# A change to a kernel

A Trainium2 kernel in raw Bass. Each change is traced through the code before it is run; then its result is given, and at the end why.

## The inputs

The reference program's inputs, by name, type and shape:

~~~text
x: float32 [3327, 256]
adj: float32 [3327, 3327]
L0_gnn_W: float32 [512, 256]
L0_gnn_a_w: float32 [256]
L0_gnn_a_b: float32 []
L0_gnn_fc_w: float32 [256, 256]
L0_gnn_fc_b: float32 [256]
L0_ffn_router_w: float32 [64, 256]
L0_ffn_w1: float32 [1024, 256]
L0_ffn_b1: float32 [1024]
L0_ffn_w2: float32 [256, 1024]
L0_ffn_b2: float32 [256]
L1_gnn_W_neigh: float32 [256, 256]
L1_gnn_b_neigh: float32 [256]
L1_gnn_W_self: float32 [256, 256]
L1_gnn_b_self: float32 [256]
L1_ffn_Wg: float32 [256, 8]
L1_ffn_bg: float32 [8]
L1_ffn_W1: float32 [8, 256, 1024]
L1_ffn_b1: float32 [8, 1024]
L1_ffn_W2: float32 [8, 512, 256]
L1_ffn_b2: float32 [8, 256]
~~~

## The kernel

This version passes the check below. Parts that the changes do not touch are left out, as marked.

~~~python
from contextlib import ExitStack
import concourse.bass as bass
from concourse import mybir
ALU = mybir.AluOpType
ACT = mybir.ActivationFunctionType
AX_X = mybir.AxisListType.X
F32 = mybir.dt.float32
F16 = mybir.dt.float16
BF16 = mybir.dt.bfloat16
F8 = mybir.dt.float8e4
I32 = mybir.dt.int32
ds = bass.ds
P = 128
N = 3327
T = -(-N // P)
NP = T * P
D = 256
KD = D // P
# ... lines 19 to 25 left out
def wait(eng, sem, value):
    if not (isinstance(value, int) and value <= 0):
        eng.wait_ge(sem, value)
# ... lines 29 to 50 left out
def settled(eng, passed, *waits):
    for sem, count in waits:
        wait(eng, sem, count)
    eng.sem_inc(passed, 1)
class RowNorm:
    def __init__(self, nc, ctx, make, name, stats):
        sb = lambda n: ctx.enter_context(nc.sbuf_tensor(f"{name}_{n}", [P, T], F32))
        self.nc, self.stats = nc, stats
        self.sum, self.mean, self.gap, self.gap2, self.m2, self.var_in, self.var, self.std, self.rstd = (
            sb(n) for n in ("sum", "mean", "gap", "gap2", "m2", "var_in", "var", "std", "rstd"))
# ... lines 61 to 66 left out
        step = Chain(dve, self.chain)
# ... lines 68 to 71 left out
        step.count = 3
# ... lines 73 to 76 left out
        step.count = 6
# ... lines 78 to 82 left out
    def normalise(self, h, rows, t):
        return self.nc.vector.tensor_scalar(h, rows, self.mean[:, ds(t, 1)], self.rstd[:, ds(t, 1)],
                                            ALU.subtract, ALU.mult)
class Chain:
    def __init__(self, eng, sem):
        self.eng, self.sem, self.count = eng, sem, 0
# ... lines 89 to 92 left out
def attention_scores(nc, t, dram):
    with ExitStack() as ctx:
        sb = lambda n, s, d=F32: ctx.enter_context(nc.sbuf_tensor(n, s, d))
        sem = semaphores(nc, ctx)
        X, H, S1, S2row, ident = t["X"], t["H"], t["S1"], t["S2row"], t["ident"]
# ... lines 98 to 100 left out
        ones = sb("ones", [P, P])
# ... lines 102 to 111 left out
        w_in, h_done, stats_done = sem("aw_in"), sem("a_h"), sem("a_stats")
# ... lines 113 to 115 left out
        block = ctx.enter_context(nc.Block())
# ... lines 117 to 119 left out
        def _(sp):
            for n, (a, b) in enumerate(XG):
                sp.dma_start(X[:, a:b, :], xv[:, a:b, :]).then_inc(x_in[n], 16)
            sp.dma_start(WT[:, :, :], dram["WT"].rearrange("(k p) n -> p k n", p=P)).then_inc(w_in, 16)
            sp.dma_start(awb[:, :, :], dram["awb"]).then_inc(w_in, 16)
            sp.dma_start(ab[:, :], dram["ab"]).then_inc(w_in, 16)
            sp.dma_start(ident[:, :], dram["ident"]).then_inc(w_in, 16)
            for n in range(len(XG)):
                sp.wait_ge(x_in[n], 16)
            sp.wait_ge(w_in, 64)
        @block.tensor
        def _(pe):
            pe.wait_ge(w_in, 64)
            for k in range(KD):
                mm = nc.tensor.matmul(psU[:, :], awb[:, k, :], WT[:, k, :], start=(k == 0), stop=(k == KD - 1))
            mm.then_inc(u_done, 1)
            pe.wait_ge(ones_set, 1)
            for n, (a, b) in enumerate(chunks):
                pe.wait_ge(diag_done, b)
                wait(pe, row_copied, n - 1)
                nc.tensor.matmul(psR[:, n % 2, 0:(b - a) * P], ones[:, :],
                                 diag[:, a:b, :].rearrange("p t j -> p (t j)"),
                                 start=True, stop=True).then_inc(row_done, 1)
        @block.scalar
        def _(act):
            act.wait_ge(u_done, 1)
            nc.scalar.copy(U[:, :], psU[:, :]).then_inc(u_copied, 1)
            norm.deviation(act)
            def tile_pair(i):
                for u in range(2):
                    act.wait_ge(h_done, i + u + 1)
                    nc.scalar.activation(H[:, i + u, 0:D], h[u][:, :], ACT.Copy, scale=H_SCALE).then_inc(hi_done, 1)
            pairs(act, tile_pair)
            for n, (a, b) in enumerate(chunks):
                act.wait_ge(row_done, n + 1)
                nc.scalar.copy(S2row[:, a * P:b * P], psR[:, n % 2, 0:(b - a) * P]).then_inc(row_copied, 1)
        @block.vector
        def _(dve):
            nc.vector.memset(ones[:, :], 1.0).then_inc(ones_set, 1)
            for n, (a, b) in enumerate(XG):
                dve.wait_ge(x_in[n], 16)
                for i in range(a, b):
                    nc.vector.bn_stats(t["stats"][:, i, :], X[:, i, :]).then_inc(stats_done, 1)
# ... lines 163 to 165 left out
            dve.wait_ge(w_in, 64)
            def tile_pair(i):
                for u in range(2):
                    wait(dve, s_done, 2 * (i + u) - 2)
                    wait(dve, lo_done, i + u - 1)
                    norm.normalise(h[u][:, :], X[:, i + u, :], i + u).then_inc(h_done, 1)
# ... lines 172 to 178 left out
                for u in range(2):
                    dve.wait_ge(hi_done, i + u + 1)
                    nc.vector.scalar_tensor_tensor(H[:, i + u, D:2 * D], h[u][:, :], H_SCALE, H[:, i + u, 0:D],
                                                   ALU.mult, ALU.subtract).then_inc(lo_done, 1)
# ... lines 183 to 191 left out
def graph_attention(nc, t, dram):
    with ExitStack() as ctx:
        sb = lambda n, s, d=F32: ctx.enter_context(nc.sbuf_tensor(n, s, d))
        sem = semaphores(nc, ctx)
        X, H, S1, S2row, ident, stats = t["X"], t["H"], t["S1"], t["S2row"], t["ident"], t["stats"]
# ... lines 197 to 216 left out
        ps = lambda n, s: ctx.enter_context(nc.psum_tensor(n, s, F32))
        psT = [ps(f"psT{u}", [P, 8 * P]) for u in range(2)]
# ... lines 219 to 226 stand in the diff
        straight_ready, sloped_ready = sem("b_straight"), sem("b_sloped")
        probs_ready, turned, hi_ready, lo_ready = (sem("b_probs"), sem("b_turned"),
# ... lines 229 to 232 left out
        block = ctx.enter_context(nc.Block())
        adjv = dram["adj"].rearrange("(t p) j -> t p j", p=P)
        slots = dram["slot_rows"].rearrange("(t s p) d -> t p s d", p=P, s=E1)
        FIRST, LAST, TOTAL = 4, T - 4, T + 3
        def live(t):
            return not isinstance(t, int) or 0 <= t < T
        @block.sync
        def _(sp):
            sp.dma_start(fcw[:, :, :], dram["fcw"].rearrange("(k p) n -> p k n", p=P)).then_inc(w_in, 16)
            sp.dma_start(fcb[:, :], dram["fcb"]).then_inc(w_in, 16)
            def load(t, u):
# ... lines 244 to 251 stand in the diff
            sp.wait_ge(zeroed, 16 * T)
        @block.gpsimd
        def _(pool):
            pool.wait_ge(w_in, 32)
            with pool.Fori(0, T) as i:
                nc.gpsimd.tensor_tensor(X[:, i, :], X[:, i, :], fcb[:, :], ALU.add).then_inc(biased, 1)
        @block.scalar
        def _(act):
# ... lines 260 to 297 left out
            act.wait_ge(pad_set, 4)
# ... lines 299 to 303 left out
            steps(act, iteration, FIRST, LAST, TOTAL)
# ... lines 305 to 311 stand in the diff
                settled(dve, mask_waits, (mask_ready, t + 1), (probs_ready, t - 1))
                nc.vector.tensor_tensor_reduce(score[u][:, 0:N], S2row[:, 0:N], bias[u][:, 0:N], 1.0, -2 * FAR,
                                               ALU.subtract, ALU.max, rowmax[u][:, :]).then_inc(masked_ready, 1)
            def shift(t, u):
                dve.wait_ge(masked_ready, t + 1)
                nc.vector.tensor_tensor(shifted[u][:, :], rowmax[u][:, :], S1[:, ds(t, 1)],
# ... lines 318 to 322 left out
            def exp_biases(t, u):
                dve.wait_ge(small, 2 * t + 2)
                nc.vector.tensor_tensor(straight[u][:, :], S1[:, ds(t, 1)], leaky[u][:, :],
                                        ALU.subtract).then_inc(shift_ready, 1)
                nc.vector.scalar_tensor_tensor(sloped[u][:, :], S1[:, ds(t, 1)], ALPHA, leaky[u][:, :], ALU.mult,
                                               ALU.subtract).then_inc(shift_ready, 1)
# ... lines 329 to 332 left out
            def lo(t, u, g):
                a, b = TG[g]
                dve.wait_ge(hi_ready, NG * t + g + 1)
                nc.vector.scalar_tensor_tensor(PTlo[u][:, a * P:b * P], psT[g % 2][:, 0:(b - a) * P], P_SCALE,
                                               PThi[u][:, a * P:b * P], ALU.mult, ALU.subtract).then_inc(lo_ready, 1)
            def invert_total(t, u):
                dve.wait_ge(probs_ready, t + 1)
                nc.vector.reciprocal(rtotal[:, ds(t, 1)], total[u][:, :]).then_inc(scale_ready, 1)
# ... lines 341 to 350 left out
            def add_projection(t):
                dve.wait_ge(biased, t + 1)
                dve.wait_ge(fc_ready, t + 1)
                nc.vector.tensor_tensor(X[:, t, :], psF[:, 0:D], X[:, t, :], ALU.add).then_inc(x_ready, 1)
            def row_stats(t):
                dve.wait_ge(x_ready, t + 1)
                nc.vector.bn_stats(stats[:, t, :], X[:, t, :]).then_inc(stats_done, 1)
# ... lines 358 to 392 left out
            dve.wait_ge(w_in, 32)
            steps(dve, iteration, FIRST, LAST, TOTAL)
        @block.tensor
        def _(pe):
            def turn(t, u, g):
# ... lines 398 to 401 left out
                wait(pe, lo_ready, NG * t + g - 1)
# ... lines 403 to 450 left out
def normalised_projection(nc, t, name, w_dram, width, out, bias=None, HT=None, H=None, after=None):
    with ExitStack() as ctx:
        make = semaphores(nc, ctx)
        sem = lambda n: make(f"{name}_{n}")
        X, ident = t["X"], t["ident"]
# ... lines 456 to 459 left out
        hT = [ctx.enter_context(nc.sbuf_tensor(f"{name}_hT{u}", [P, KD, P], F32)) for u in range(2)]
        psT = [ctx.enter_context(nc.psum_tensor(f"{name}_psT{u}", [P, 512], F32)) for u in range(2)]
        psO = [ctx.enter_context(nc.psum_tensor(f"{name}_psO{u}", [P, 512], F32)) for u in range(2)]
        w_in, turned, hT_ready, copied, projected, out_ready = (sem("w"), sem("turned"), sem("hT"), sem("copied"),
                                                                sem("projected"), sem("out"))
        hi_ready, lo_ready, bias_ready = sem("hi"), sem("lo"), sem("bias")
        if bias is not None:
            bias_sb = ctx.enter_context(nc.sbuf_tensor(name + "_bias", [P, 2, width], F32))
        block = ctx.enter_context(nc.Block())
        loads = 1 + len(bias or ())
        @block.sync
        def _(sp):
            sp.dma_start(W[:, :, :], w_dram.rearrange("(k p) n -> p k n", p=P)).then_inc(w_in, 16)
            if bias is not None:
                for n, b in enumerate(bias):
                    sp.dma_start(bias_sb[:, n, :], b).then_inc(w_in, 16)
            if after is not None:
                after(sp)
            sp.wait_ge(w_in, 16 * loads)
        @block.scalar
        def _(act):
            def tile_pair(i):
                for u in range(2):
                    if H is not None:
                        act.wait_ge(h_done, i + u + 1)
                        nc.scalar.activation(H[:, i + u, 0:D], h[u][:, :], ACT.Copy,
                                             scale=H_SCALE).then_inc(hi_ready, 1)
                    act.wait_ge(turned, i + u + 1)
                    wait(act, projected, i + u - 1)
                    nc.scalar.copy(hT[u][:, :, :].rearrange("p k n -> p (k n)"), psT[u][:, 0:D]).then_inc(hT_ready, 1)
                    if HT is not None:
                        nc.scalar.copy(HT[:, :, ds((i + u) * P, P)],
                                       psT[u][:, 0:D].rearrange("p (k n) -> p k n", k=KD)).then_inc(copied, 1)
            norm.deviation(act)
            pairs(act, tile_pair)
        @block.tensor
        def _(pe):
            def turn(t, u):
                pe.wait_ge(h_done, t + 1)
                wait(pe, copied if HT is not None else hT_ready, t - 1)
                for k in range(KD):
                    mm = nc.tensor.transpose(psT[u][:, k * P:(k + 1) * P], h[u][:, k * P:(k + 1) * P], ident[:, :])
                mm.then_inc(turned, 1)
            def iteration(t, u):
                if not isinstance(t, int) or t + 1 < T:
                    turn(t + 1, 1 - u)
                pe.wait_ge(hT_ready, t + 1)
                wait(pe, out_ready, t - 1)
                for k in range(KD):
                    mm = nc.tensor.matmul(psO[u][:, 0:width], hT[u][:, k, :], W[:, k, :], start=(k == 0),
                                          stop=(k == KD - 1))
                mm.then_inc(projected, 1)
            turn(0, 0)
            pe.wait_ge(w_in, 16 * loads)
            steps(pe, iteration, 2, T - 2, T)
        @block.vector
        def _(dve):
            def normalise(t, u):
                wait(dve, turned, t - 1)
                if H is not None:
                    wait(dve, lo_ready, t - 1)
                norm.normalise(h[u][:, :], X[:, t, :], t).then_inc(h_done, 1)
# ... lines 522 to 548 left out
class TopTwo:
    def __init__(self, nc, ctx, name, E):
        sb = lambda n, s, d=F32: ctx.enter_context(nc.sbuf_tensor(f"{name}_{n}", s, d))
        self.nc, self.E = nc, E
        self.descending = sb("descending", [P, E])
# ... lines 554 to 556 left out
        self.best = [sb(f"best{k}", [P, T]) for k in range(2)]
        self.one_hot = [sb(f"one_hot{k}", [P, T, E]) for k in range(2)]
    def steps(self, step, logits):
        nc, E, v = self.nc, self.E, self.nc.vector
        full = [P, T, E]
        for k in range(2):
            src = logits if k == 0 else self.rest
# ... lines 564 to 580 left out
E1 = 8
F1 = 512
KF = F1 // P
NS = (2 * NP - E1) // P + E1
SLOT_TILES = E1 * T
# ... lines 586 to 588 left out
def capacity_ffn(nc, t, dram):
    with ExitStack() as ctx:
        sb = lambda n, s, d=F32: ctx.enter_context(nc.sbuf_tensor(n, s, d))
        sem = semaphores(nc, ctx)
        X, HT, L = t["X"], t["HT"], t["L0"]
# ... lines 594 to 601 left out
        before = sb("before", [P, T, E0])
        sums = [sb(f"sums{k}", [P, T, E0]) for k in range(2)]
        tri = sb("tri", [P, P], F16)
        ones = sb("ones16", [P, P], F16)
        z, rz, e2, gate, held = (sb(n, [P, T]) for n in ("z", "rz", "e2", "gate", "held"))
        share = [sb(f"share{k}", [P, T]) for k in range(2)]
# ... lines 608 to 611 left out
        w1_in, w_in, r_in = sem("c_w1"), sem("c_w"), sem("c_r")
        hidden, active, y_done, y_copied = sem("c_hidden"), sem("c_active"), sem("c_y"), sem("c_ycp")
        chain, chosen_ready, counted, before_ready, exp_in, exp_out = (sem("c_chain"), sem("c_chosen"), sem("c_counted"),
                                                               sem("c_before"), sem("c_expin"), sem("c_expout"))
# ... lines 616 to 627 left out
        block = ctx.enter_context(nc.Block())
        W = T * E0 // RC
        @block.sync
        def _(sp):
            sp.dma_start(top.descending[:, :], dram["desc0"]).then_inc(r_in, 16)
            sp.dma_start(w1[:, :, :], dram["w1T"].rearrange("(k p) n -> p k n", p=P)).then_inc(w1_in, 16)
            sp.dma_start(b1[:, :], dram["b1c"]).then_inc(w1_in, 16)
            sp.dma_start(tri[:, :], dram["tri"]).then_inc(r_in, 16)
            sp.dma_start(ones[:, :], dram["ones"]).then_inc(r_in, 16)
            sp.dma_start(w2[:, :, :], dram["w2T"].rearrange("(k p) n -> p k n", p=P)).then_inc(w_in, 16)
            sp.dma_start(b2[:, :], dram["b2"]).then_inc(w_in, 16)
            def weights(e, u):
                if not isinstance(e, int) or e < E1:
                    wait(sp, parts_ready, e - 1)
                    sp.dma_start(stage[u][:, :], dram["eW1"][:, ds(e, 1), :].rearrange("p e n -> p (e n)")
                                 ).then_inc(stage_in[u], 16)
                if not isinstance(e, int) or e > 0:
                    sp.wait_ge(parts_ready, e)
                    sp.dma_start(dram["w1_parts"][:, ds(e - 1, 1), :].rearrange("p e n -> p (e n)"),
                                 parts[1 - u][:, :, :, :].rearrange("p k h n -> p (k h n)")
                                 ).then_inc(parts_stored[1 - u], 16)
            steps(sp, weights, 2, E1, E1 + 1)
            sp.wait_ge(r_in, 48)
            sp.wait_ge(w_in, 32)
            for u in range(2):
                sp.wait_ge(parts_stored[u], 8 * E1)
        @block.gpsimd
        def _(pool):
            def share_peak(e, u):
                settled(pool, peak_waits, (peak_ready, e + 1))
                pool.dma_start(dram["peaks"][ds(e, 1), :].rearrange("e p -> p e"), peak[u][:, :]).then_inc(peak_out, 16)
                settled(pool, peak_waits, (peak_out, 16 * (e + 1)))
                pool.dma_start(peaks[u][:, :], dram["peaks"][ds(e, 1), :].to_broadcast([P, P])).then_inc(peak_in[u], 16)
            steps(pool, share_peak, 2, E1, E1)
        @block.tensor
        def _(pe):
# ... lines 664 to 707 left out
        def _(act):
            def iteration(c, u):
                for m in range(MF):
                    act.wait_ge(hidden, MF * c + (m // 2 + 1) * 2)
                    if m == 0:
                        wait(act, y_done, 2 * (c - 1))
                    nc.scalar.activation(G[u][:, m, :], psH[m // 2 % 2][:, (m % 2) * CH:(m % 2 + 1) * CH], ACT.Gelu,
                                         bias=b1[:, m:m + 1]).then_inc(active, 1)
            def take(c):
                for s in range(2):
                    act.wait_ge(y_done, 2 * c + s + 1)
                    nc.scalar.copy(Y[:, c * 2 + s, :], psY[s][:, 0:D]).then_inc(y_copied, 1)
            act.wait_ge(w1_in, 32)
            iteration(0, 0)
            iteration(1, 1)
            take(0)
            act.wait_ge(exp_in, 1)
            nc.scalar.activation(top.rest[:, :, :], top.rest[:, :, :], ACT.Exp).then_inc(exp_out, 1)
            act.wait_ge(exp_in, 2)
            nc.scalar.activation(e2[:, :], held[:, :], ACT.Exp).then_inc(exp_out, 1)
            with act.Fori(2, NCH - 2, 2) as c:
                for u in range(2):
                    iteration(c + u, u)
                    take(c + u - 1)
            iteration(NCH - 1, (NCH - 1) % 2)
            take(NCH - 2)
            take(NCH - 1)
        @block.vector
        def _(dve):
            v = nc.vector
            step = Chain(dve, chain)
            full = [P, T, E0]
# ... lines 740 to 743 left out
            v.tensor_tensor(top.rest[:, :, :], L[:, :, :], wide(top.best[0][:, :], full),
                            ALU.subtract).then_inc(exp_in, 1)
            v.tensor_tensor(held[:, :], top.best[1][:, :], top.best[0][:, :], ALU.subtract).then_inc(exp_in, 1)
# ... lines 747 to 750 left out
            def split(e, u):
                dve.wait_ge(peak_in[u], 8 * (e - u) + 16)
                v.tensor_reduce(top_peak[:, :], peaks[u][:, :], AX_X, ALU.max).then_inc(scaled, 1)
# ... lines 754 to 764 left out
                rows = stage[u][:, :].rearrange("p (k n) -> p k n", k=KD)
                v.tensor_scalar(parts[u][:, :, 0, :], rows, w_scale[:, :], None, ALU.mult).then_inc(parts_hi, 1)
                dve.wait_ge(parts_hi, e + 1)
                v.scalar_tensor_tensor(parts[u][:, :, 1, :], rows, w_scale[:, :], parts[u][:, :, 0, :], ALU.mult,
                                       ALU.subtract).then_inc(parts_ready, 1)
# ... lines 770 to 797 left out
            def residual(i):
# ... lines 799 to 804 left out
                v.bn_stats(t["stats"][:, i, :], X[:, i, :]).then_inc(stats_done, 1)
            dve.wait_ge(w_in, 32)
# ... lines 807 to 822 left out
def mean_aggregation(nc, t, dram):
    with ExitStack() as ctx:
        sb = lambda n, s, d=F32: ctx.enter_context(nc.sbuf_tensor(n, s, d))
        sem = semaphores(nc, ctx)
        X, H, own, ident = t["X"], t["H"], t["own"], t["ident"]
# ... lines 828 to 833 left out
        agg = [sb(f"mean{u}", [P, D]) for u in range(2)]
        aggT = [sb(f"meanT{u}", [P, KD, P]) for u in range(2)]
        out = [sb(f"summed{u}", [P, D]) for u in range(2)]
        one_hot, best, slot_f, running = t["one_hot"], t["best"], t["slot_f"], t["running"]
        row_stats = [sb(f"row_stats{u}", [P, 6]) for u in range(2)]
        moments = sb("moments", [P, 2, 2])
        eps, std = sb("eps", [P, 1]), sb("std", [P, 2])
# ... lines 841 to 847 stand in the diff
        rank = sb("rank", [P, 2])
        placed = sb("placed", [P, 2, 2, E1])
        chosen = sb("chosen1", [P, 2, E1], F16)
        tri, ones = sb("tri1", [P, P], F16), t["ones"]
        slot_i = sb("slot_i", [P, 2, 2], I32)
# ... lines 853 to 858 left out
        w_in, half_ready, ones_set = sem("d_w"), sem("d_half"), sem("d_ones")
# ... lines 860 to 864 left out
        h_ready, h_turned, hT_ready, logits_done = sem("d_h"), sem("d_h_turned"), sem("d_hT"), sem("d_logits")
        logits_taken, chain, chosen_ready, counted = (sem("d_taken"), sem("d_chain"), sem("d_chosen"), sem("d_counted"))
        placed_ready = sem("d_placed")
        counts_taken, rows_ready, scatter_waits, scattered = (sem("d_counts_taken"), sem("d_rows"),
                                                              sem("d_scatter_waits"), sem("d_scattered"))
        block = ctx.enter_context(nc.Block())
        adjv = dram["adjT"]
        FIRST, LAST, TOTAL = 6, T, T + 6
        def live(t):
            return not isinstance(t, int) or 0 <= t < T
        @block.sync
# ... lines 876 to 882 stand in the diff
                    if not (isinstance(i, int) and i + u < 2):
                        wait(sp, half_ready, i + u - 1)
                        sp.dma_start(adjf[u][:, :], adjv[i + u, :, :]).then_inc(adj_in[u], 16)
                if with_weights:
                    flat = t["W1"][:, :, :, :, :].rearrange("p e k h n -> p (e k h n)")
                    part = KD * 2 * 2 * F1
                    sp.dma_start(flat[:, ds(i * (part // 2), part)],
                                 dram["w1_parts"].rearrange("p e n -> p (e n)")[:, ds(i * (part // 2), part)]
                                 ).then_inc(W1_in, 16)
            load_pair(0, True)
            with sp.Fori(2, 2 * E1 - 1, 2) as i:
# ... lines 894 to 900 stand in the diff
            def half(t, u):
# ... lines 902 to 927 left out
        def _(pe):
# ... lines 929 to 951 left out
            def turn_rows(i):
                pe.wait_ge(h_ready, i + 2)
# ... lines 954 to 976 left out
            def body(i):
# ... lines 978 to 989 left out
                if live(i - 4):
# ... lines 991 to 997 stand in the diff
        def _(dve):
            v = nc.vector
# ... lines 1000 to 1006 stand in the diff
                dve.wait_ge(deg_ready, t + 1)
# ... lines 1008 to 1012 left out
            def residual(t, u):
                dve.wait_ge(proj_ready, t + 1)
                wait(dve, x_ready, t - 1)
                v.tensor_tensor(out[u][:, :], psF[u][:, 0:D], own[:, t, :], ALU.add).then_inc(out_ready, 1)
# ... lines 1017 to 1023 stand in the diff
                    settled(dve, moment_waits, (x_ready, i + u + 1), (moments_ready, i))
                    v.bn_stats(row_stats[u][:, :], X[:, i + u, :]).then_inc(stats_done, 1)
                for u in range(2):
                    settled(dve, moment_waits, (stats_done, i + u + 1), (rstd_ready, 2 * i))
                    v.bn_aggr(moments[:, u, :], row_stats[u][:, :]).then_inc(moments_ready, 1)
                dve.wait_ge(moments_ready, i + 2)
                v.tensor_copy(mean[:, ds(i, 2)], moments[:, :, 0]).then_inc(rstd_ready, 2)
                dve.wait_ge(std_ready, i + 2)
                v.reciprocal(rstd[:, ds(i, 2)], std[:, :]).then_inc(rstd_ready, 2)
# ... lines 1033 to 1039 stand in the diff
                done = [0]
                def step(instruction):
                    done[0] += 1
                    instruction.then_inc(chain, 1)
                    dve.wait_ge(chain, at + done[0])
                pair = [P, 2, E1]
                dve.wait_ge(logits_done, i + 2)
                v.tensor_tensor(logits[:, :, :].rearrange("p u e -> p (u e)"), psR[:, 0:2 * E1],
                                bg[:, :, :].rearrange("p u e -> p (u e)"), ALU.add).then_inc(logits_taken, 2)
                dve.wait_ge(logits_taken, i + 2)
                for k in range(2):
                    src = (logits, rest)[k]
# ... lines 1052 to 1066 left out
                v.tensor_tensor(chosen[:, :, :], one_hot[:, 0, ds(i, 2), :], one_hot[:, 1, ds(i, 2), :],
                                ALU.add).then_inc(chosen_ready, 1)
# ... lines 1069 to 1075 stand in the diff
                v.tensor_tensor(running[:, :], running[:, :], chosen[:, 0, :], ALU.add).then_inc(placed_ready, 1)
                dve.wait_ge(placed_ready, 3 * i + 2)
                v.tensor_tensor(running[:, :], running[:, :], chosen[:, 1, :], ALU.add).then_inc(counts_taken, 2)
                for k in range(2):
                    v.tensor_tensor(placed[:, k, :, :], place[:, :, :], one_hot[:, k, ds(i, 2), :],
                                    ALU.mult).then_inc(placed_ready, 1)
                dve.wait_ge(placed_ready, 3 * i + 4)
                for k in range(2):
                    v.tensor_reduce(slot_f[:, k, ds(i, 2)], placed[:, k, :, :], AX_X, ALU.add).then_inc(placed_ready, 1)
                dve.wait_ge(placed_ready, 3 * i + 6)
                v.tensor_copy(slot_i[:, :, :], slot_f[:, :, ds(i, 2)]).then_inc(rows_ready, 2)
# ... lines 1087 to 1099 left out
                    write_slots(i - 6)
            tile_pairs(dve, body, FIRST, LAST, TOTAL)
# ... lines 1102 to 1111 stand in the diff
            with pool.Fori(2, T - 1, 2) as i:
                body(i)
            pool.wait_ge(scattered, 16 * 2 * T)
def expert_ffn(nc, t, dram):
    with ExitStack() as ctx:
        sb = lambda n, s, d=F32: ctx.enter_context(nc.sbuf_tensor(n, s, d))
# ... lines 1118 to 1137 stand in the diff
        silu = [sb(f"silu{u}", [P, F1]) for u in range(2)]
        act_sb = [sb(f"act{u}", [P, F1]) for u in range(2)]
        actT = [sb(f"actT{u}", [P, KF, P]) for u in range(2)]
        ys = [sb(f"ys{u}", [P, D]) for u in range(2)]
        ps = lambda n, w: ctx.enter_context(nc.psum_tensor(n, [P, w], F32))
        psH = [ps(f"ePsH{u}", 2 * F1) for u in range(2)]
        psX, psA = ps("ePsX", 512), ps("ePsA", 512)
        psY = [ps(f"ePsY{u}", 512) for u in range(2)]
# ... lines 1146 to 1152 stand in the diff
        c_in, chain, total_ready, tables_ready = sem("f_in"), sem("f_chain"), sem("f_total"), sem("f_tables")
# ... lines 1154 to 1160 stand in the diff
        def tile_expert(eng, s):
# ... lines 1162 to 1183 stand in the diff
        @block.tensor
        def _(pe):
            def turn_rows(s, u):
                pe.wait_ge(x_in[u], 8 * (s - u) + 16)
                wait(pe, lo_ready, s)
                for k in range(KD):
                    mm = nc.tensor.transpose(psX[:, k * P:(k + 1) * P], xs[u][:, k * P:(k + 1) * P], ident[:, :])
                mm.then_inc(x_turned, 1)
            def iteration(s, u):
                if live(s):
                    e = tile_expert(pe, s)
                    pe.wait_ge(lo_ready, s + 1)
# ... lines 1196 to 1202 left out
                    mm.then_inc(h_ready, 1)
# ... lines 1204 to 1212 left out
                if live(s - 2):
# ... lines 1214 to 1217 left out
                    wait(pe, ys_ready, s - 3)
# ... lines 1219 to 1228 left out
        def _(act):
            def rows_back(s, u):
                act.wait_ge(x_turned, s + 1)
                wait(act, h_ready, s - 1)
                nc.scalar.activation(xT_hi[u][:, :, :].rearrange("p k n -> p (k n)"), psX[:, 0:D], ACT.Copy,
                                     scale=H_SCALE).then_inc(hi_ready, 1)
            def iteration(s, u):
# ... lines 1236 to 1240 left out
                    nc.scalar.copy(actT[1 - u][:, :, :].rearrange("p k n -> p (k n)"), psA[:, :]).then_inc(actT_ready, 1)
                if live(s):
# ... lines 1243 to 1249 stand in the diff
            act.wait_ge(gap_ready, 1)
            nc.scalar.activation(grown[:, :], gap[:, :], ACT.Exp).then_inc(grown_ready, 1)
# ... lines 1252 to 1255 left out
        @block.vector
        def _(dve):
# ... lines 1258 to 1263 stand in the diff
                                       ALU.subtract).then_inc(lo_ready, 1)
            def iteration(s, u):
                if live(s):
                    e = tile_expert(dve, s)
                    dve.wait_ge(h_ready, s + 1)
# ... lines 1269 to 1277 left out
                if live(s - 2):
                    e = tile_expert(dve, s - 2)
                    dve.wait_ge(y_ready, s - 1)
                    if isinstance(s, int) and s == 2:
# ... lines 1282 to 1291 stand in the diff
            step(v.tensor_reduce(tiles[:, :], over[:, :, :], AX_X, ALU.add))
            step(v.tensor_copy(ends[0][:, :], tiles[:, :]))
# ... lines 1294 to 1304 left out
            step(v.tensor_tensor(passed[:, :, :], passed[:, :, :],
                                 move[:, :].unsqueeze(1).to_broadcast([P, NS, E1]), ALU.mult))
            step(v.tensor_reduce(shift[:, :], passed[:, :, :], AX_X, ALU.add))
            step(v.tensor_tensor(shift[:, :], shift[:, :], tile_f[:, :], ALU.add))
            step(v.tensor_scalar(shift[:, :], shift[:, :], float(SLOT_TILES - 1), None, ALU.min))
            v.tensor_copy(source[:, :], shift[:, :]).then_inc(tables_ready, 1)
            dve.wait_ge(tables_ready, 2)
# ... lines 1312 to 1325 stand in the diff
            step(v.tensor_tensor(share[1][:, :], grown[:, :], share[0][:, :], ALU.mult))
# ... lines 1327 to 1351 stand in the diff
                    if k == 0:
                        dve.wait_ge(added, n + 1)
        @block.sync
        def _(sp):
            for n in range(T):
                sp.wait_ge(done, n + 1)
                rows = min(P, N - n * P)
                sp.dma_start(out[n * P:n * P + rows, :], X[0:rows, n, :]).then_inc(stored, 16)
            sp.wait_ge(stored, 16 * T)
def gnn_program(nc, dram, out):
    with ExitStack() as ctx:
        sb = lambda n, s, d=F32: ctx.enter_context(nc.sbuf_tensor(n, s, d))
        t = {"X": sb("X", [P, T, D]), "ident": sb("ident", [P, P]), "stats": sb("stats", [P, T, 6])}
        with ExitStack() as att:
            t["H"] = att.enter_context(nc.sbuf_tensor("H", [P, T, 2 * D], F16))
            sa = lambda n, s, d=F32: att.enter_context(nc.sbuf_tensor(n, s, d))
            t["S1"] = sa("S1", [P, T])
            t["S2row"] = sa("S2row", [P, NP])
# ... lines 1370 to 1372 left out
        with ExitStack() as ffn:
            t["HT"] = ffn.enter_context(nc.sbuf_tensor("HT", [P, KD, NP], F32))
# ... lines 1375 to 1381 stand in the diff
        t["slot_f"] = sb("slot_f", [P, 2, T])
        t["running"] = sb("running", [P, E1], F16)
        t["ones"] = sb("ones1", [P, P], F16)
        t["W1_in"] = ctx.enter_context(nc.semaphore("W1_in"))
        t["adj_in"] = [ctx.enter_context(nc.semaphore(f"adjT_in{u}")) for u in range(2)]
        with ExitStack() as experts:
            t["W1"] = experts.enter_context(nc.sbuf_tensor("W1", [P, E1, KD, 2, 2 * F1], F16))
            with ExitStack() as agg:
                t["H"] = agg.enter_context(nc.sbuf_tensor("H2", [P, T, 2 * D + 2], F16))
                t["own"] = agg.enter_context(nc.sbuf_tensor("own", [P, T, D], F32))
# ... lines 1392 to 1395 left out
                normalised_projection(nc, t, "self", dram["WsT"], D, t["own"], bias=(dram["b_self"], dram["b_neigh"]),
                                      H=t["H"], after=first_tiles)
# ... lines 1398 to 1400 left out
def kernel(**inputs):
# ... lines 1402 to 1405 left out
    full = lambda v, shape: np.ascontiguousarray(np.broadcast_to(v, shape))
# ... lines 1407 to 1409 left out
    arrays = {
# ... lines 1411 to 1424 left out
        "b1c": flip(a["L0_ffn_b1"].reshape(MF, P)),
        "b2": full(a["L0_ffn_b2"], (P, D)),
# ... lines 1427 to 1429 left out
        "Wg": a["L1_ffn_Wg"],
# ... lines 1431 to 1437 stand in the diff
        "eW1": np.ascontiguousarray(a["L1_ffn_W1"].reshape(E1, KD, P, 2 * F1).transpose(2, 0, 1, 3)
                                    ).reshape(P, E1, KD * 2 * F1),
        "eW2": np.ascontiguousarray(a["L1_ffn_W2"].reshape(E1, KF, P, D).transpose(2, 0, 1, 3)),
        "eb1": full(a["L1_ffn_b1"], (P, E1, 2 * F1)),
        "eb2": full(a["L1_ffn_b2"], (P, E1, D)),
        "b_self": full(a["L1_gnn_b_self"], (P, D)),
        "b_neigh": full(a["L1_gnn_b_neigh"], (P, D)),
    }
# ... lines 1446 to 1453 stand in the diff
    gnn_program(nc, dram, out)
    r = run_bass_kernel_spmd(nc, [{k + "_dram": v for k, v in arrays.items()}], core_ids=[0])
    return r.results[0]["out_dram"]
~~~

## The check

Each version is built for the chip and then run in the instruction-level simulator with its race detector on. The run must end, and the outputs must be finite and agree with the reference within bounds. A version can fail by a data race, a semaphore race, a deadlock, NaN or inf, wrong values, a read of memory that it has not written, or a refusal by the build. The simulator fills memory that was never written with NaN and refuses most reads of bytes that still belong to an earlier tile.

## Change 1, to the kernel above

~~~diff
--- before.py
+++ after.py
@@ -219,8 +219,8 @@
         acc = [ps(f"acc{u}", [P, 2 * D]) for u in range(2)]
         psA = ps("psA", [P, 512])
         psF = ps("psF", [P, 512])
-        zero = sb("zero", [P, D])
-        zeroed = sem("b_zeroed")
+        blank = sb("blank", [P, D + 1])
+        zeroed, spare_in = sem("b_zeroed"), sem("b_spare")
         adj_in = [sem(f"b_adj{u}") for u in range(2)]
         w_in, pad_set, mask_waits = sem("b_w"), sem("b_pad"), sem("b_mask_waits")
         mask_ready, masked_ready, small, shift_ready = sem("b_mask"), sem("b_masked"), sem("b_small"), sem("b_shift")
@@ -244,8 +244,10 @@
                 if live(t):
                     wait(sp, mask_ready, t - 1)
                     sp.dma_start(adjf[u][:, :], adjv[t, :, :]).then_inc(adj_in[u], 16)
-                    sp.dma_start(slots[t, :, :, :], zero[:, :].unsqueeze(1).to_broadcast([P, E1, D])
+                    sp.dma_start(slots[t, :, :, :], blank[:, :].unsqueeze(1).to_broadcast([P, E1, D + 1])
                                  ).then_inc(zeroed, 16)
+            sp.dma_start(blank[:, D:D + 1], dram["spare"]).then_inc(spare_in, 16)
+            sp.wait_ge(spare_in, 16)
             sp.wait_ge(pad_set, 4)
             steps(sp, load, FIRST, LAST, T)
             sp.wait_ge(w_in, 32)
@@ -305,7 +307,7 @@
         @block.vector
         def _(dve):
             nc.vector.memset(big[:, :], FAR).then_inc(pad_set, 1)
-            nc.vector.memset(zero[:, :], 0.0).then_inc(pad_set, 1)
+            nc.vector.memset(blank[:, 0:D], 0.0).then_inc(pad_set, 1)
             for u in range(2):
                 nc.vector.memset(probs[u][:, N:NP], 0.0).then_inc(pad_set, 1)
             def masked(t, u):
@@ -841,7 +843,8 @@
         mean, rstd = sb("mean_all", [P, T]), sb("rstd_all", [P, T])
         h = [sb(f"h_r{u}", [P, D]) for u in range(2)]
         hT = sb("hT_r", [P, 2, KD, P])
-        rows = [sb(f"rows{u}", [P, D]) for u in range(2)]
+        rows = [sb(f"rows{u}", [P, 2, D + 1]) for u in range(2)]
+        places = sb("places", [P, T, 2])
         Wg, bg = sb("Wg", [P, KD, E1]), sb("bg", [P, 2, E1])
         descending, region = sb("descending", [P, 2, E1]), sb("region", [P, 2, E1])
         logits, score, rest, place = (sb(n, [P, 2, E1]) for n in ("logits", "score", "rest", "place"))
@@ -876,7 +879,8 @@
         def _(sp):
             sp.dma_start(Wn[:, :, :], dram["WnT"].rearrange("(k p) n -> p k n", p=P)).then_inc(w_in, 16)
             sp.dma_start(Wg[:, :, :], dram["Wg"].rearrange("(k p) n -> p k n", p=P)).then_inc(w_in, 16)
-            for to, name in ((bg, "bg"), (descending, "desc1"), (region, "region"), (tri, "tri"), (ones, "ones")):
+            for to, name in ((bg, "bg"), (descending, "desc1"), (region, "region"), (tri, "tri"), (ones, "ones"),
+                             (places, "places")):
                 sp.dma_start(to[...], dram[name]).then_inc(w_in, 16)
             def load_pair(i, with_weights):
                 for u in range(2):
@@ -894,7 +898,7 @@
                 load_pair(i, True)
             with sp.Fori(2 * E1, T - 1, 2) as i:
                 load_pair(i, False)
-            sp.wait_ge(w_in, 16 * 7)
+            sp.wait_ge(w_in, 16 * 8)
             sp.wait_ge(W1_in, 16 * E1)
         @block.scalar
         def _(act):
@@ -991,7 +995,7 @@
                     route(i - 4)
                 if live(i - 6):
                     count(i - 6)
-            pe.wait_ge(w_in, 16 * 7)
+            pe.wait_ge(w_in, 16 * 8)
             pe.wait_ge(ones_set, 3)
             tile_pairs(pe, body, FIRST, LAST, TOTAL)
         @block.vector
@@ -1000,7 +1004,7 @@
             v.memset(eps[:, :], EPS).then_inc(ones_set, 1)
             v.memset(H[:, :, D:D + 1], 1.0).then_inc(ones_set, 1)
             v.memset(running[:, :], 0.0).then_inc(ones_set, 1)
-            dve.wait_ge(w_in, 16 * 7)
+            dve.wait_ge(w_in, 16 * 8)
             def aggregate(t, u):
                 dve.wait_ge(acc_ready, t + 1)
                 v.tensor_scalar(degree[u][:, :], acc[u][:, D:D + 1], EPS, None, ALU.add).then_inc(deg_ready, 1)
@@ -1017,7 +1021,7 @@
                 dve.wait_ge(out_ready, t + 1)
                 v.scalar_tensor_tensor(X[:, t, :], out[u][:, :], 0.0, X[:, t, :], ALU.max, ALU.add).then_inc(x_ready, 1)
             def normalise(to, t):
-                return v.tensor_scalar(to[:, :], X[:, t, :], mean[:, ds(t, 1)], rstd[:, ds(t, 1)], ALU.subtract,
+                return v.tensor_scalar(to, X[:, t, :], mean[:, ds(t, 1)], rstd[:, ds(t, 1)], ALU.subtract,
                                        ALU.mult)
             def row_norm(i):
                 for u in range(2):
@@ -1033,7 +1037,7 @@
                 dve.wait_ge(rstd_ready, 2 * i + 4)
                 wait(dve, h_turned, i)
                 for u in range(2):
-                    normalise(h[u], i + u).then_inc(h_ready, 1)
+                    normalise(h[u][:, :], i + u).then_inc(h_ready, 1)
             STEPS = 10
             def two_best(i):
                 at = i * (STEPS // 2)
@@ -1069,7 +1073,9 @@
             def write_slots(i):
                 wait(dve, scattered, 32 * i)
                 for u in range(2):
-                    normalise(rows[u], i + u).then_inc(rows_ready, 1)
+                    for k in range(2):
+                        normalise(rows[u][:, k, 0:D], i + u).then_inc(rows_ready, 1)
+                    v.tensor_copy(rows[u][:, :, D], places[:, i + u, :]).then_inc(rows_ready, 1)
                 dve.wait_ge(counted, i + 2)
                 v.tensor_tensor(place[:, :, :].rearrange("p u e -> p (u e)"), psR[:, 2 * E1:4 * E1],
                                 region[:, :, :].rearrange("p u e -> p (u e)"), ALU.add).then_inc(placed_ready, 1)
@@ -1102,10 +1108,10 @@
         @block.gpsimd
         def _(pool):
             def body(i):
-                settled(pool, scatter_waits, (rows_ready, 2 * i + 4))
+                settled(pool, scatter_waits, (rows_ready, 4 * i + 8))
                 for k in range(2):
                     for u in range(2):
-                        pool.indirect_dma_start(out=dram["slot_rows"], in_=rows[u][:, :], in_offset=None,
+                        pool.indirect_dma_start(out=dram["slot_rows"], in_=rows[u][:, k, :], in_offset=None,
                                                 out_offset=bass.IndirectOffsetOnAxis(ap=slot_i[:, k, u:u + 1], axis=0)
                                                 ).then_inc(scattered, 16)
             body(0)
@@ -1118,20 +1124,19 @@
         sem = semaphores(nc, ctx)
         W1, ident, ones = t["W1"], t["ident"], t["ones"]
         W2 = sb("W2", [P, E1, KF, D])
-        one_hot, best, slot_f, slots, share = t["one_hot"], t["best"], t["slot_f"], t["slots"], t["share"]
+        best, share = t["best"], t["share"]
         expert, source = sb("expert", [P, NS], I32), sb("source", [P, NS], I32)
         limits, over = sb("limits", [P, E1, T]), sb("over", [P, E1, T])
         tile_no, passed = sb("tile_no", [P, NS, E1]), sb("passed", [P, NS, E1])
         tile_f, expert_f, shift = (sb(n, [P, NS]) for n in ("tile_f", "expert_f", "shift"))
-        totals, tiles, move, base = (sb(n, [P, E1]) for n in ("totals", "tiles", "move", "base"))
+        totals, tiles, move = (sb(n, [P, E1]) for n in ("totals", "tiles", "move"))
         ends = [sb(f"ends{k}", [P, E1]) for k in range(2)]
-        region = sb("region_e", [P, E1])
-        moved = sb("moved", [P, T, E1])
-        offset = sb("offset", [P, T])
+        kept = sb("kept", [P, NS])
+        place = [sb(f"place{u}", [P, 1], I32) for u in range(2)]
         gap, grown, denominator = sb("gap", [P, T]), sb("odds", [P, T]), sb("denominator", [P, T])
         b1 = sb("eb1", [P, E1, 2 * F1])
         b2 = sb("eb2", [P, E1, D])
-        xs = [sb(f"xs{u}", [P, D]) for u in range(2)]
+        xs = [sb(f"xs{u}", [P, D + 1]) for u in range(2)]
         xT_hi = [sb(f"xT_hi{u}", [P, KD, P], F16) for u in range(2)]
         xT_lo = [sb(f"xT_lo{u}", [P, KD, P], F16) for u in range(2)]
         hb = [sb(f"hb{u}", [P, 2 * F1]) for u in range(2)]
@@ -1146,7 +1151,7 @@
         b_in, b2_in = sem("f_b"), sem("f_b2")
         x_in = [sem(f"f_x{u}") for u in range(2)]
         stored = [sem(f"f_stored{u}") for u in range(2)]
-        lo_ready = sem("f_lo")
+        lo_ready, place_kept, place_ready = sem("f_lo"), sem("f_kept"), sem("f_place")
         x_turned, hi_ready, h_ready, hb_ready, silu_ready, act_ready = (sem("f_xt"), sem("f_xT"), sem("f_h"), sem("f_hb"),
                                                                         sem("f_silu"), sem("f_act"))
         a_turned, actT_ready, y_ready, ys_ready = sem("f_at"), sem("f_aT"), sem("f_y"), sem("f_ys")
@@ -1154,7 +1159,6 @@
         gap_ready, grown_ready, W2_in, store_waits = (sem("f_gap"), sem("f_grown"), sem("f_W2"), sem("f_store_waits"))
         block = ctx.enter_context(nc.Block())
         src = dram["slot_rows"].rearrange("(s p) d -> s p d", p=P)
-        dst = dram["slot_out"].rearrange("(s p) d -> s p d", p=P)
         FIRST, LAST, TOTAL = 4, NS - 3 + (NS - 1) % 2, NS + 3
         def live(s):
             return not isinstance(s, int) or 0 <= s < NS
@@ -1162,22 +1166,27 @@
             return eng.value_load(expert[0:1, ds(s, 1)], min_val=0, max_val=E1 - 1)
         @block.sync
         def _(sp):
-            for to, name in ((limits, "limits"), (tile_no, "tile_no"), (region, "region_e"), (tile_f, "tile_f")):
+            for to, name in ((limits, "limits"), (tile_no, "tile_no"), (tile_f, "tile_f")):
                 sp.dma_start(to[...], dram[name]).then_inc(c_in, 16)
             sp.dma_start(b1[:, :, :], dram["eb1"]).then_inc(b_in, 16)
             sp.wait_ge(tables_ready, 2)
             def load(s, u):
                 row_tile = sp.value_load(source[0:1, ds(s, 1)], min_val=0, max_val=SLOT_TILES - 1)
                 wait(sp, x_turned, s - 1)
+                wait(sp, place_kept, s - 1)
                 sp.dma_start(xs[u][:, :], src[ds(row_tile, 1), :, :].rearrange("s p d -> p (s d)")
                              ).then_inc(x_in[u], 16)
             steps(sp, load, 2, NS - 1, NS)
-            sp.wait_ge(c_in, 64)
+            sp.wait_ge(c_in, 48)
         @block.gpsimd
         def _(pool):
             def store(s, u):
-                settled(pool, store_waits, (ys_ready, s + 1))
-                pool.dma_start(dst[s, :, :], ys[u][:, :]).then_inc(stored[u], 16)
+                settled(pool, store_waits, (ys_ready, s + 1), (place_ready, s + 1))
+                if not isinstance(s, int) or s > 0:
+                    settled(pool, store_waits, (stored[1 - u], 8 * (s + u)))
+                pool.indirect_dma_start(out=dram["results"], in_=ys[u][:, :], in_offset=None,
+                                        out_offset=bass.IndirectOffsetOnAxis(ap=place[u][:, 0:1], axis=0)
+                                        ).then_inc(stored[u], 16)
             steps(pool, store, 2, NS - 1, NS)
             for u in range(2):
                 pool.wait_ge(stored[u], 16 * ((NS + 1 - u) // 2))
@@ -1243,7 +1252,7 @@
                     act.wait_ge(hb_ready, s + 1)
                     wait(act, act_ready, s - 1)
                     nc.scalar.activation(silu[u][:, :], hb[u][:, 0:F1], ACT.Silu).then_inc(silu_ready, 1)
-            act.wait_ge(c_in, 64)
+            act.wait_ge(c_in, 48)
             act.wait_ge(b_in, 16)
             act.dma_start(W2[:, :, :, :], dram["eW2"]).then_inc(W2_in, 16)
             act.dma_start(b2[:, :, :], dram["eb2"]).then_inc(b2_in, 16)
@@ -1258,6 +1267,7 @@
             v = nc.vector
             def rows_lo(s, u):
                 dve.wait_ge(hi_ready, s + 1)
+                v.tensor_copy(kept[:, ds(s, 1)], xs[u][:, D:D + 1]).then_inc(place_kept, 1)
                 wait(dve, h_ready, s - 1)
                 v.scalar_tensor_tensor(xT_lo[u][:, :, :].rearrange("p k n -> p (k n)"), psX[:, 0:D], H_SCALE,
                                        xT_hi[u][:, :, :].rearrange("p k n -> p (k n)"), ALU.mult,
@@ -1282,10 +1292,12 @@
                         dve.wait_ge(b2_in, 16)
                     if live(s - 4):
                         dve.wait_ge(stored[u], 8 * (s - 4 - u) + 16)
+                    dve.wait_ge(place_kept, s - 1)
+                    v.tensor_copy(place[u][:, :], kept[:, ds(s - 2, 1)]).then_inc(place_ready, 1)
                     v.tensor_tensor(ys[u][:, :], psY[u][:, 0:D], b2[:, e, :], ALU.add).then_inc(ys_ready, 1)
             step = Chain(dve, chain)
             v.tensor_tensor(gap[:, :], best[:, 1, :], best[:, 0, :], ALU.subtract).then_inc(gap_ready, 1)
-            dve.wait_ge(c_in, 64)
+            dve.wait_ge(c_in, 48)
             dve.wait_ge(total_ready, 1)
             step(v.tensor_copy(totals[:, :], psY[0][:, 0:E1]))
             step(v.tensor_tensor(over[:, :, :], wide(totals[:, :], [P, E1, T]), limits[:, :, :], ALU.is_gt))
@@ -1312,14 +1324,6 @@
             rows_lo(0, 0)
             dve.wait_ge(b_in, 16)
             steps(dve, iteration, FIRST, LAST, TOTAL)
-            step(v.tensor_tensor(base[:, :], a[:, :], tiles[:, :], ALU.subtract))
-            step(v.scalar_tensor_tensor(base[:, :], base[:, :], float(P), region[:, :], ALU.mult, ALU.subtract))
-            for k in range(2):
-                step(v.tensor_tensor(moved[:, :, :], one_hot[:, k, :, :],
-                                     base[:, :].unsqueeze(1).to_broadcast([P, T, E1]), ALU.mult))
-                step(v.tensor_reduce(offset[:, :], moved[:, :, :], AX_X, ALU.add))
-                step(v.tensor_tensor(offset[:, :], offset[:, :], slot_f[:, k, :], ALU.add))
-                step(v.tensor_copy(slots[k][:, :], offset[:, :]))
             dve.wait_ge(grown_ready, 1)
             step(v.tensor_scalar(denominator[:, :], grown[:, :], 1.0, None, ALU.add))
             step(v.reciprocal(share[0][:, :], denominator[:, :]))
@@ -1327,25 +1331,23 @@
 def combine_and_store(nc, t, dram, out):
     with ExitStack() as ctx:
         sem = semaphores(nc, ctx)
-        X, slots, share = t["X"], t["slots"], t["share"]
+        X, share = t["X"], t["share"]
         results = ctx.enter_context(nc.sbuf_tensor("results", [P, T, 2, D], F32))
         groups = [(n, min(n + 4, T)) for n in range(0, T, 4)]
         fetched = [sem(f"g_fetched{n}") for n in range(len(groups))]
         added, done, stored = sem("g_added"), sem("g_done"), sem("g_stored")
         block = ctx.enter_context(nc.Block())
-        @block.gpsimd
-        def _(pool):
-            for n in range(T):
+        @block.scalar
+        def _(act):
+            src = dram["results"][0:2 * NP, :].rearrange("(k t p) d -> k p t d", k=2, p=P)
+            for n, (a, b) in enumerate(groups):
                 for k in range(2):
-                    pool.indirect_dma_start(out=results[:, n, k, :], in_=dram["slot_out"], out_offset=None,
-                                            in_offset=bass.IndirectOffsetOnAxis(ap=slots[k][:, n:n + 1], axis=0)
-                                            ).then_inc(fetched[n // 4], 16)
+                    act.dma_start(results[:, a:b, k, :], src[k, :, a:b, :]).then_inc(fetched[n], 16)
         @block.vector
         def _(dve):
             for n in range(T):
                 if n % 4 == 0:
-                    a, b = groups[n // 4]
-                    dve.wait_ge(fetched[n // 4], 32 * (b - a))
+                    dve.wait_ge(fetched[n // 4], 32)
                 for k in range(2):
                     nc.vector.scalar_tensor_tensor(X[:, n, :], results[:, n, k, :], share[k][:, n:n + 1], X[:, n, :],
                                                    ALU.mult, ALU.add).then_inc(added if k == 0 else done, 1)
@@ -1375,7 +1377,6 @@
             t["L0"] = ffn.enter_context(nc.sbuf_tensor("L0", [P, T, E0], F32))
             normalised_projection(nc, t, "r0p", dram["rwT"], E0, t["L0"], HT=t["HT"])
             capacity_ffn(nc, t, dram)
-        t["slots"] = [sb(f"slots{k}", [P, T], I32) for k in range(2)]
         t["share"] = [sb(f"part{k}", [P, T]) for k in range(2)]
         t["one_hot"] = sb("one_hot", [P, 2, T, E1])
         t["best"] = sb("best", [P, 2, T])
@@ -1431,7 +1432,8 @@
         "bg": full(a["L1_ffn_bg"], (P, 2, E1)),
         "desc1": full(np.arange(E1, 0, -1, dtype=np.float32), (P, 2, E1)),
         "region": full(NP * np.arange(E1, dtype=np.float32), (P, 2, E1)),
-        "region_e": full(NP * np.arange(E1, dtype=np.float32), (P, E1)),
+        "spare": np.arange(2 * NP, 2 * NP + P, dtype=np.float32).reshape(P, 1),
+        "places": np.ascontiguousarray(np.arange(2 * NP, dtype=np.float32).reshape(2, T, P).transpose(2, 1, 0)),
         "tile_f": full(np.arange(NS, dtype=np.float32), (P, NS)),
         "limits": full(P * np.arange(T, dtype=np.float32), (P, E1, T)),
         "tile_no": full(np.arange(NS, dtype=np.float32)[:, None], (P, NS, E1)),
@@ -1446,8 +1448,8 @@
     nc = bacc.Bacc("TRN2", target_bir_lowering=False, num_devices=1)
     dram = {k: nc.dram_tensor(k + "_dram", v.shape, mybir.dt.from_np(v.dtype), kind="ExternalInput").ap()
             for k, v in arrays.items()}
-    for name, tiles in (("slot_rows", SLOT_TILES), ("slot_out", NS)):
-        dram[name] = nc.dram_tensor(name, (tiles * P, D), F32, kind="Internal").ap()
+    dram["slot_rows"] = nc.dram_tensor("slot_rows", (SLOT_TILES * P, D + 1), F32, kind="Internal").ap()
+    dram["results"] = nc.dram_tensor("results_dram", (2 * NP + P, D), F32, kind="Internal").ap()
     dram["w1_parts"] = nc.dram_tensor("w1_parts", (P, E1, KD * 2 * 2 * F1), F16, kind="Internal").ap()
     dram["peaks"] = nc.dram_tensor("peaks", (E1, P), F32, kind="Internal").ap()
     out = nc.dram_tensor("out_dram", (N, D), F32, kind="ExternalOutput").ap()
~~~

### Trace

1. The hunks, in order.
- graph_attention: `zero` [P,256] becomes `blank` [P,257]; new semaphore `spare_in`.
- SP: loads `blank[:, D:D+1]` from `spare`, waits `spare_in`; the fill broadcasts 257 columns.
- DVE memset covers `blank[:, 0:D]`.
- mean_aggregation: `rows[u]` becomes [P,2,257]; new `places` [P,T,2].
- `places` load on `w_in`; waits go from 16·7 to 16·8 on SP, PE, DVE.
- `normalise` takes an access pattern.
- `write_slots`: two normalises and one copy per `u` on `rows_ready`.
- Pool waits `rows_ready` 4i+8 and scatters `rows[u][:, k, :]`.
- expert_ffn: `region`, `base`, `moved`, `offset`, `dst` go; `kept`, `place[u]` come; `xs` is 257 wide.
- New `place_kept`, `place_ready`; `c_in` goes from 64 to 48; `load` waits `place_kept`.
- `store` becomes an indirect scatter into `results`, with a wait on `stored[1 - u]`.
- DVE: copies into `kept` and into `place[u]`; the slot tail is removed.
- combine: plain ACT loads, `fetched` wait 32.
- Host: `spare`, `places`, DRAM `slot_rows` (257 wide), `results` (6784 rows).

2. Sizes. T = 26, NP = 3328, NS = (6656−8)//128 + 8 = 59, SLOT_TILES = 208.

3. `blank`. Is the fill issued before both writers finish? SP runs `wait_ge(spare_in, 16)` and `wait_ge(pad_set, 4)` ahead of `steps(sp, load, ...)`. `pad_set` still counts big, blank and two probs: 4. The DMA writes column 256 and DVE columns 0 to 255, which are disjoint bytes. The `spare` load is one element per partition, a last dimension of size 1 on both sides, same dtype, so no cast is asked of the SP queue. Unused row p of every slot tile carries 6656+p.

4. `w_in`. Wn, Wg and six small loads make 8 DMAs, 128 in all, and the three printed waits say 128. The DVE wait precedes the first read of `places`. The ACT body of this block is partly left out.

5. `rows_ready`. Per pair: 2 × (2 + 1) = 6 increments, plus 2 from the `slot_i` copy, so 8. Pair i = 0 waits 8, i = 2 waits 16, i = 24 waits 104 = 13 × 8. Could the next pair's increments fill the count? `wait(dve, scattered, 32 * i)` holds pair i until all 4 scatters of each earlier pair are complete (i = 2: 64; i = 24: 768), so the count stops at each multiple of 8. That wait also guards the rewrite of `rows` and `slot_i`. The three writes per `u` hit [k, 0:256] and [:, 256], no shared bytes. `rows[u][:, :, D]` and `places[:, i + u, :]` are both [P,2]; the value is k·3328 + t·128 + p, exact in fp32.

6. `c_in`. Three loads give 48, matched on SP, ACT and DVE.

7. The copy into `kept[:, s]`. It reads `xs[u][:, 256]` after `hi_ready` s+1. ACT raises that after `x_turned` s+1, which PE raises after `x_in[u]` reaches 8(s−u)+16. So the load is complete by a chain of waits. The reload at s+2 waits `place_kept` ≥ s+1, the increment of this very copy. Does that wait lock? `rows_lo(s)` needs only load s and its transposes, and the copy sits before the `h_ready` wait; load s+2 already waited `x_turned` s+1. The transposes use `xs[u][:, k*P:(k+1)*P]`, columns 0 to 255, with a row of 1028 bytes, aligned to 4. No cycle appears.

8. The copy into `place[u]`. In iteration s it reads `kept[:, s-2]` after `place_kept` ≥ s−1. That is met by the (s−1)th increment, from `rows_lo(s-2)`, all from DVE in order. The first case s = 2 needs 1; the last, s = 60, needs 59, the total. Its previous reader is store s−4, covered by `dve.wait_ge(stored[u], 8 * (s - 4 - u) + 16)` just above: s = 4, u = 0 waits 16; s = 5, u = 1 waits 16. The neighbour writes `ys[u]`, a different tensor. Store index s−2 has parity u, so it uses the same `place[u]`.

9. The store chain. `8 * (s + u)` on `stored[1 - u]`: s = 1 waits `stored[0]` 16 (store 0); s = 2 waits `stored[1]` 16 (store 1); s = 3 waits 32 (stores 0, 2); s = 58 waits 464 = 29 × 16 (odd stores 1 to 57). Each store follows the completion of the one before, so at most one is in flight and repeated writes of spare rows are ordered. Final waits: 30 × 16 and 29 × 16, as issued. `store_waits` is only incremented in the printed lines.

10. Are the indices of one scatter unique? The Trainium skill, DMA: Bandwidth & Descriptors, warns that a repeated destination index within one indirect DMA keeps one writer's data. A tile holds real places, each (k, token) scattered once, and spare values 6656+p, distinct by partition. The largest is 6783, inside 6784 rows.

11. Surplus tiles. NS is an upper bound, so trailing s may lie past the last expert's tiles. If such an s reread a live tile under another expert, it would overwrite real rows, which the old gather never saw. The printed lines form `shift` = Σ passed·move + s, capped at 207. The lines that define `passed`, `move` and `expert` (1294 to 1304) are left out. In the printed form, the cap lands on tile 207, the last tile of expert 7's region, live only if expert 7 holds more than 3200 rows. A tile that is not live carries only spare indices. No fault follows from the printed lines.

12. Coverage of `results`. All 26 tiles route 128 rows to two experts, with no printed mask on pad rows, so rows 0 to 6655 each get a write, provided every live slot tile is visited, as the old gather also required. `"(k t p) d -> k p t d"` gives row k·3328 + t·128 + p, the same numbering as `places`.

13. combine. Two DMAs per group raise `fetched[n]` to 32; the last group (24, 26) also has two. Only both together reach 32. The stores of the earlier block are awaited by Pool at its end, the same wait that covered `slot_out`, and ACT now reads where Pool did; the block boundary carries this order, as it does for `slot_rows`, scattered by Pool and read by SP. The removed Pool block held no waits.

14. Removed DVE tail. It takes chain steps only; `step` counts what is issued, so the later steps renumber themselves. `slots` has no remaining printed user.

15. Space. mean_aggregation grows by 2 × (2056 − 1024) + 208, about 2.2 KiB per partition. The printed large tensors there are X 26,624, W1 65,536, H2 26,728 and own 26,624 bytes; the adjacency buffers are left out, so the total cannot be formed. expert_ffn shrinks slightly.

16. Weighing. Every count agrees, and each new read has a writer ordered before it. The riskiest new access is the scatter through `place[u]` into `results`: its offsets are closed by `(place_ready, s + 1)`, its overlap on spare rows by `(stored[1 - u], 8 * (s + u))`, and the rewrite of `place[u]` by the `stored[u]` wait. What remains open rests on unprinted lines: space, and the source of surplus tiles. The forecast is a pass.

Verdict before the run: it passes the check (chance of passing: 66 in 100).

### Result

The version passed the check.

## Why change 1 passed

A near version failed with a data race:

~~~text
RaceCondition: Single-core race (core 0)
WRITE(results_dram) without proper synchronization with prior op WRITE(results_dram) that updates f_stored0 to 448, but this WRITE only waited on f_stored0 >= 432 since its last clear or decrement (224 increments before that are not counted). Both are SDMA packets (numbered per (queue, engine) ring, over the whole run, in the order their producers registered them): prior is packet #122 on SWDGE queue 0 (qPoolDynamic) engine 8; current is packet #123 on SWDGE queue 0 (qPoolDynamic) engine 8: same ring (engine 8), but no packet from #122 up to (not including) #123 carries DMB or WB, and a bit on [cut]
[cut]
~~~

From that version to this one:

~~~diff
--- before.py
+++ after.py
@@ -1183,4 +1183,6 @@
             def store(s, u):
                 settled(pool, store_waits, (ys_ready, s + 1), (place_ready, s + 1))
+                if not isinstance(s, int) or s > 0:
+                    settled(pool, store_waits, (stored[1 - u], 8 * (s + u)))
                 pool.indirect_dma_start(out=dram["results"], in_=ys[u][:, :], in_offset=None,
                                         out_offset=bass.IndirectOffsetOnAxis(ap=place[u][:, 0:1], axis=0)
~~~

The easiest place to break is the new indirect scatter into `results`. Every unused row of a slot tile carries the place that `blank` received from `spare`, 2·NP + p = 6656 + p. Two stores s−1 and s whose tiles both have partition p unused therefore write the same DRAM row.

The rule, from the Trainium skill, DMA: Bandwidth & Descriptors: two DMAs on one queue or engine are not ordered; the issuer must wait on the first one's completion semaphore. The message agrees: same ring, engine 8, still unordered.

The line `settled(pool, store_waits, (stored[1 - u], 8 * (s + u)))` supplies that wait. Without it, store s is ordered only through DVE's `wait_ge(stored[u], 8 * (s - 4 - u) + 16)`, which reaches store s−2, not s−1. The message fits: the prior write raises `f_stored0` to 448 = 28 × 16, the 28th even store, s = 54. The current write is likely s = 55. It had seen 432, the count store 54 inherited from store 52. The added line waits 8 × 56 = 448 there.

In the kernel before the change, `dst[s, :, :]` gave each store its own tile. The overlapping rows are likely spare ones, which `[0:2 * NP, :]` never reads back, so the outputs would likely be unharmed on a chip (not run).

The trace in hindsight. Step 9 decided it: it tied the `stored[1 - u]` wait to the repeated spare-row writes, the race the near version shows. One sentence of step 7 is too narrow: `rows_lo(s)` does not need "only load s and its transposes", because `rows_back`, which raises `hi_ready`, also waits `h_ready` for s−1. That is the work of tile s−2, which does not wait on load s+2, so the step's conclusion stands. Steps 4, 11, 12 and 15 rested on left-out lines, and step 13's order across the block boundary on an analogy with `slot_rows`. The pass settles these for the simulator and these inputs: the space fits, no surplus tile spoiled real rows, the rows that combine reads were written, and no race was reported at the boundary. It settles nothing about the chip.

To carry over. When per-tile stores to disjoint rows become indirect scatters with shared dump rows for padding, check that each scatter waits on the completion semaphore of the one just before it. The double-buffer wait on the same slot reaches only two stores back.
